# A change to a kernel

A Trainium2 kernel in raw Bass. Each change is traced through the code before it is run; then its result is given, and at the end why.

## The inputs

From the reference program:

~~~python
kernel_name = 'mk_adj_preln_d2_adj_r2_659172'
_drawn_inputs = setup_inputs
def setup_inputs(seed: int=0):
    np.random.seed(seed)
    _w = jnp.asarray
    def _rec_inputs():
        import jax
        import jax.numpy as jnp
        _gk = jax.random.key(seed)
        x = -0.0005207 + 1.001 * jax.random.normal(jax.random.fold_in(_gk, 1), (8192, 128), jnp.float32)
        _a = jax.random.bernoulli(jax.random.fold_in(_gk, 2), 0.00195312, (8192, 8192))
        _a = jnp.logical_or(_a, jnp.swapaxes(_a, -1, -2))
        _a = jnp.logical_or(_a, jnp.eye(8192, dtype=bool))
        _af = _a.astype(jnp.float32)
        adj = _af
        return (x, adj)
    x, adj = _rec_inputs()
    def _L0_gnn_setup():
        import jax, jax.numpy as jnp
        import numpy as np
        N = 4096
        D = 128
        ALPHA = 0.2
        NEG_INF = -9000000000000000.0
        key = jax.random.key(seed)
        k1, k2, k3, k4, k5, k6 = jax.random.split(key, 6)
        inputs = jax.random.normal(k1, (N, D), dtype=jnp.float32)
        adj = (jax.random.uniform(k2, (N, N)) < 32.0 / N).astype(jnp.float32)
        adj = jnp.maximum(adj, jnp.eye(N, dtype=jnp.float32))
        cmt_weight = jax.random.uniform(k3, (N, 1), dtype=jnp.float32)
        W = jax.random.normal(k4, (D, D), dtype=jnp.float32) * (1.0 / np.sqrt(D))
        a1 = jax.random.normal(k5, (D, 1), dtype=jnp.float32) * 0.1
        a2 = jax.random.normal(k6, (D, 1), dtype=jnp.float32) * 0.1
        return {'inputs': inputs, 'adj': adj, 'cmt_weight': cmt_weight, 'W': W, 'a1': a1, 'a2': a2}
    _L0_gnn_all = _L0_gnn_setup()
    _L0_gnn_in = {k: v for k, v in _L0_gnn_all.items() if k in ('cmt_weight', 'W', 'a1', 'a2')}
    del _L0_gnn_all
    def _L1_gnn_setup():
        import jax, jax.numpy as jnp
        import numpy as np
        N = 10000
        D = 128
        F = 128
        K = F // 8
        key = jax.random.key(seed)
        k1, k2, k3, k4, k5 = jax.random.split(key, 5)
        h = jax.random.normal(k1, (N, D), dtype=jnp.float32)
        adj = jax.random.uniform(k2, (N, N), dtype=jnp.float32)
        W1 = jax.random.normal(k3, (D, K), dtype=jnp.float32) * 0.05
        W2 = jax.random.normal(k4, (K, D, F), dtype=jnp.float32) * 0.05
        b = jax.random.normal(k5, (K, F), dtype=jnp.float32) * 0.05
        return {'h': h, 'adj': adj, 'W1': W1, 'W2': W2, 'b': b}
    _L1_gnn_all = _L1_gnn_setup()
    _L1_gnn_in = {k: v for k, v in _L1_gnn_all.items() if k in ('W1', 'W2', 'b')}
    del _L1_gnn_all
    return {'x': x, 'adj': adj, 'L0_gnn_cmt_weight': _L0_gnn_in['cmt_weight'], 'L0_gnn_W': _L0_gnn_in['W'], 'L0_gnn_a1': _L0_gnn_in['a1'], 'L0_gnn_a2': _L0_gnn_in['a2'], 'L1_gnn_W1': _L1_gnn_in['W1'], 'L1_gnn_W2': _L1_gnn_in['W2'], 'L1_gnn_b': _L1_gnn_in['b']}
def setup_inputs(seed=0):
    import zlib
    import numpy as np
    out = dict(_drawn_inputs(seed))
    spreads = {}
    factors = {'L0_gnn_a1': 6.427, 'L1_gnn_b': 6.357}
    for name, (base, spread) in spreads.items():
        noise = np.random.default_rng([zlib.crc32(name.encode()), seed]).standard_normal(out[name].shape)
        drawn = base * np.exp(spread * noise) if base else spread * noise
        out[name] = jnp.asarray(drawn.astype(out[name].dtype))
    for name, factor in factors.items():
        out[name] = (out[name] * factor).astype(out[name].dtype)
    return out
~~~

## The kernel

This version passes the check below. Parts that the changes do not touch are left out, as marked.

~~~python
from contextlib import ExitStack
import concourse.bass as bass
from concourse import mybir
FP32 = mybir.dt.float32
BF16 = mybir.dt.bfloat16
FP32R = mybir.dt.float32r
U8 = mybir.dt.uint8
U32 = mybir.dt.uint32
ALU = mybir.AluOpType
ACT = mybir.ActivationFunctionType
AX = mybir.AxisListType
EPS = 1e-5
SLOPE = 0.2
EDGE = 64.0
def build(nc, x, adj, W, a1, a2, W1, W2, b, out):
    N, D = x.shape
    K = W1.shape[1]
    P = 128
    T = 8
    BLK = P * T
    NB = N // BLK
    NT = NB * T
    C = T // 2
    HB = 512
    IT = NB // 2
    HT = T // 2
    assert NB == T and BLK == 2 * HB and D == P
# ... lines 28 to 37 stand in the diff
    credit_d = nc.dram_tensor("credit_d", [1, P], FP32).ap()
    ctx = ExitStack()
    with ctx:
        def sb(name, shape, dt=FP32):
            return ctx.enter_context(nc.sbuf_tensor(name, shape, dt))
        def bank(name):
            return ctx.enter_context(nc.psum_tensor(name, [P, HB], FP32))
        def sem(name):
            return ctx.enter_context(nc.semaphore(name))
        adj_sb = sb("adj_sb", [P, 4, HT * BLK])
        wh_mask = sb("wh_mask", [P, NT * (D + 2) + BLK * T // 2])
        mt = sb("mt", [P, 2, Y, BLK])
        msgs_at = nc.sbuf_base - 4 * (NT * (D + 2) + BLK * T // 2 + C * BLK)
        msgs = nc.alloc_sbuf_tensor_at("msgs", [P, NT, 2, D], FP32R, offset=msgs_at)
        mask32 = sb("mask32", [P, 2, 2, BLK], FP32R)
        p_sb = sb("p_sb", [P, 4, BLK])
        prod = sb("prod", [P, K, D])
        zb = sb("zb", [P, 2, BLK])
        ut = sb("ut", [P, T, D + 1])
        small = sb("small", [P, HB + D])
# ... lines 58 to 60 left out
        ident = sb("ident", [P, P])
# ... lines 62 to 65 left out
        xt = sb("xt", [P, T, D])
# ... lines 67 to 77 left out
        bcol = sb("bcol", [P, NT])
        qcol = sb("qcol", [P, NT])
        zcol = sb("zcol", [P, NT])
# ... lines 81 to 85 left out
        hsum = sb("hsum", [P, 2 * NB])
        hsum1 = sb("hsum1", [P, 1])
        whsum = sb("whsum", [P, D])
        den = sb("den", [P, T])
        empty = sb("empty", [P, T])
        rden = sb("rden", [P, T])
        whx = wh_mask[:, 0:NT * (D + 2)].rearrange("p (n f) -> p n f", f=D + 2)
        wh = whx[:, :, 0:D]
        fcol = whx[:, :, D:D + 2]
        w_sb = wx_sb[:, 0:D]
        wa = wx_sb[:, D:D + 2]
# ... lines 97 to 107 stand in the diff
        hT4 = p_sb[:, 2, :].rearrange("p (s n) -> p s n", s=2)
        stat8 = p_sb[:, 3, 0:NT * 6].rearrange("p (t s) -> p t s", s=6)
        mv8 = p_sb[:, 3, NT * 6:NT * 8].rearrange("p (t s) -> p t s", s=2)
        std8 = p_sb[:, 3, NT * 8:NT * 9]
        rstd8 = p_sb[:, 3, NT * 9:NT * 10]
        masks = adj_sb[:, :, :].rearrange("p s n -> p (s n)").bitcast(U8)\
            .rearrange("p (s i y n b) -> p s i y n b", s=4, i=2, y=Y, b=4)
        masks_w = adj_sb[:, :, :].rearrange("p s n -> p (s n)")\
# ... lines 116 to 123 stand in the diff
        hw_ps = [bank("hw_ps0"), bank("hw_ps1")]
        u_ps = ot_ps[2]
        h_ps = bank("h_ps")
        zbf = zb[:, :, :].rearrange("p s n -> p (s n)")
        acc_ps = [*mt_ps, *ot_ps[0:2]]
        y_ps = [*hw_ps, u_ps, h_ps]
        ROW = D + 1
        GROUPS = [(0, 3), (3, 6), (6, 8)]
        NODE = h_ps[:, D:D + K]
        BIAS = h_ps[:, D + K:D + K + D]
        par_in = sem("par_in")
        w2_in = sem("w2_in")
        x_in = [sem(f"x_in{i}") for i in range(NB)]
        consts = sem("consts")
        setup_pe = sem("setup_pe")
        setup_act = sem("setup_act")
# ... lines 140 to 152 left out
        z0_copied = sem("z0_copied")
        z_stored = sem("z_stored")
        zb_in = sem("zb_in")
        adj_in = [sem(f"adj_in{q}") for q in range(4)]
# ... lines 157 to 166 left out
        xt_in = sem("xt_in")
# ... lines 168 to 196 left out
        out_stored = sem("out_stored")
# ... lines 198 to 206 left out
        def dve_count(first, t, ib):
            return sum(on_dve(first, v, h) for v in range(NT) for h in range(2) if (v, h) <= (t, ib))
        def act_count(first, t, ib):
            return sum(not on_dve(first, v, h) for v in range(NT) for h in range(2) if (v, h) <= (t, ib))
        first_dve = dve_count(True, NT, 0)
        first_act = act_count(True, NT, 0)
        def ends_block(jg):
            return isinstance(jg, int) and jg == IT - 1
        def attention_loop(eng, turn, start_block=None, end_block=None, alone=False):
            def one_block(ib, finish, last):
# ... lines 217 to 219 left out
                    turn(ib * IT, ib, 0, finish, False)
                with eng.Fori(1 if alone or not finish else 0, IT - 1) as jg:
                    turn(ib * IT + jg, ib, jg, finish, False)
                turn(ib * IT + IT - 1, ib, IT - 1, finish, last)
                if end_block:
                    end_block(ib)
            one_block(0, False, False)
            with eng.Fori(0, NB - 2) as before:
                one_block(before + 1, True, False)
            one_block(NB - 1, True, True)
        @block.sync
# ... lines 231 to 238 stand in the diff
                n = 2 * i + p
                block = maskT_d[bass.ds(2 * jg + p, 1), bass.ds(ib, 1), :, :, :, :]
                sp.wait_ge(squared, n + 1)
                sp.sem_inc(past_sp, 1)
                for a in range(A):
                    sp.dma_start(block[:, :, :, :, a, :].rearrange("j i y (x s) w -> (j i s) (y x) w", s=SQ),
                                 sq[a * SQ:(a + 1) * SQ, :, :]).then_inc(sq_stored, 16)
                sp.wait_ge(sq_stored, 16 * A * (n + 1))
                sp.sem_inc(past_sp, 1)
                sp.wait_ge(p_ready, READY + T * (n - 1))
                sp.sem_inc(past_sp, 1)
                sp.dma_start(mt[:, p, :, :], block.rearrange("j i y p a w -> (j i p) y (a w)")).then_inc(mt_in[p], 16)
            def turn(i, ib, jg, finish, last):
                for p in range(2):
# ... lines 253 to 262 stand in the diff
                        turn_back(i - 1, ib - 1, IT - 1, p)
            attention_loop(sp, turn, alone=True)
            for p in range(2):
                turn_back(NB * IT - 1, NB - 1, IT - 1, p)
            for q in range(4):
                sp.wait_ge(adj_cast[q], NB * IT)
            def load_messages(s):
                sp.dma_start(msgs[:, s * T:(s + 1) * T, :, :].rearrange("p n c f -> p (n c f)").bitcast(FP32),
                             msg_d[:, s * T:(s + 1) * T, :].rearrange("p n f -> p (n f)").bitcast(FP32))\
                  .then_inc(msgs_in[s], 16)
            def load_masks(ii, s):
                q = s % 4
                if isinstance(ii, int) and s >= 4:
                    sp.wait_ge(conv_dve, dve_count(True, (s - 3) * T - 1, 1))
                    sp.wait_ge(conv_act, act_count(True, (s - 3) * T - 1, 1))
                elif not isinstance(ii, int):
                    sp.wait_ge(conv_dve, first_dve + (ii - 1) * NT + (s - 3) * T)
                    sp.sem_inc(past_sp, 1)
                    done = act_count(True, (s + 5) * T - 1, 1) if s < 4 else first_act + (s - 3) * T
                    sp.wait_ge(conv_act, (ii - 1) * NT + done)
                    sp.sem_inc(past_sp, 1)
                sp.dma_start(masks_w[:, q, :, :],
                             maskT_d[s, bass.ds(2 * ii, 2), :, :, :, :].rearrange("i y p a w -> p (i y) (a w)"))\
                  .then_inc(masks_in[q], 16)
            def load_kept(ii):
                sp.wait_ge(out_ready, ii * 4 + 4)
                sp.dma_start(keeps[:, :, :], keep_d[:, bass.ds(2 * T * ii, 2 * T), :]).then_inc(keeps_in, 16)
            for s in range(4):
                load_masks(0, s)
            for r in range(4):
                sp.wait_ge(p_used[r], 4 * NB * IT)
            for s in range(NB - 1):
                sp.wait_ge(kept, (s + 1) * T + 2)
# ... lines 296 to 299 left out
            with sp.Fori(0, NB // 2 - 1) as before:
                for s in range(NB):
                    load_masks(before + 1, s)
                sp.wait_ge(kept, NT + 2)
                load_kept(before + 1)
        @block.gpsimd
        def _(pool):
            pool.sem_inc(prod_read, 1)
            pool.sem_inc(kept, 1)
            pool.memset(ident[:, :], 0.0).then_inc(consts, 1)
            pool.memset(ident16[:, :], 0.0).then_inc(consts, 1)
            pool.wait_ge(consts, 2)
            for m in (ident, ident16):
# ... lines 313 to 321 left out
            def confirm(p, count):
                pool.wait_ge(msg_out[p], 16 * count)
                pool.wait_ge(keep_out[p], 16 * count)
                pool.sem_inc(kept, 1)
# ... lines 326 to 333 left out
            def finish_tile(p, u, m):
# ... lines 335 to 340 left out
                pool.sem_inc(past_pool, 1)
                pool.tensor_copy(high, msg32[:, :]).then_inc(cut_step, 1)
                pool.wait_ge(cut_step, 2 * m + 1)
                pool.tensor_tensor(low, msg32[:, :], high.bitcast(FP32), ALU.subtract).then_inc(cut_step, 1)
                pool.wait_ge(cut_step, 2 * m + 2)
                pool.sem_inc(past_pool, 1)
                pool.dma_start(msg_d[:, bass.ds(m, 1), :].bitcast(FP32), msg[:, p:p + 1, :].bitcast(FP32))\
                    .then_inc(msg_out[p], 16)
                pool.wait_ge(node_copied, 2 * m + 3)
                pool.wait_ge(xn_done, m + 1)
                pool.sem_inc(past_pool, 1)
# ... lines 352 to 358 stand in the diff
            for i in range(2, NB):
                rows = wh[:, T * i:T * (i + 1), :]
                pool.tensor_tensor(rows, rows, bcol[:, T * i:T * (i + 1)].unsqueeze(2).to_broadcast([P, T, D]),
                                   ALU.mult).then_inc(wh_scaled2, 1)
            pool.wait_ge(z_stored, 16)
            def start_block(ib, last):
                if not last:
                    if not (isinstance(ib, int) and ib == 0):
                        pool.wait_ge(zb_in, 16 * ib)
                    pool.wait_ge(p_ready, READY + T * NB * ib)
                    load_z(ib + 1)
            def finish_block(ib):
                with pool.Fori(0, IT) as jg:
                    for p in range(2):
                        u = ib * IT + jg
# ... lines 374 to 381 left out
            pool.wait_ge(sq_stored, 16 * A * NB * NB)
            for mi in range(T):
# ... lines 384 to 386 left out
                else:
                    pool.wait_ge(keep_out[1 - p], 16 * (u + 1))
                    pool.sem_inc(kept, 1)
# ... lines 390 to 401 left out
            pool.sem_inc(kept, 1)
        @block.scalar
        def _(act):
            act.dma_start(w_sb[:, :], W).then_inc(par_in, 16)
            act.dma_start(a12[:, 0:1], a1).then_inc(par_in, 16)
            act.dma_start(a12[:, 1:2], a2).then_inc(par_in, 16)
            act.dma_start(b_sb[:, :], b).then_inc(par_in, 16)
            act.dma_start(wcat[:, K * D:K * D + K], W1).then_inc(par_in, 16)
            act.sem_inc(node_copied, 1)
            act.sem_inc(hw_scaled[0], 1)
            act.sem_inc(hw_scaled[1], 1)
            act.wait_ge(setup_pe, 2)
            act.activation(tr_sb[:, :], u_ps[:, 0:D], ACT.Copy).then_inc(setup_act, 1)
            act.activation(w1T, u_ps[0:K, D:2 * D], ACT.Copy).then_inc(setup_act, 1)
            act.wait_ge(setup_pe, 4)
# ... lines 417 to 423 stand in the diff
                   .then_inc(std8_done, 1)
            def project(i):
                for g in range(2):
                    act.wait_ge(xnT_done, 2 * i + g + 1)
                    if i:
                        act.wait_ge(wh_done, 3 * (i - 1) + 2 + g)
                    act.activation(hT4[:, g, :], mt_ps[g][:, :], ACT.Relu,
                                   accum_out=hsum[:, 2 * i + g:2 * i + g + 1]).then_inc(hT_done, 1)
                for g, (t0, t1) in enumerate(GROUPS):
                    act.wait_ge(wh_done, 3 * i + g + 1)
# ... lines 434 to 440 stand in the diff
                ins = act.activation(m8[:, t:t + HT // 2, :].rearrange("p t n -> p (t n)"),
                                     adj_sb[:, q, part * (HT // 2) * BLK:(part + 1) * (HT // 2) * BLK], ACT.Copy,
                                     scale=EDGE)
                if part == 1:
                    ins.then_inc(adj_cast[q], 1)
            deviation(0)
            for i in range(NB):
                if i + 1 < NB:
                    deviation(i + 1)
                project(i)
                if 1 <= i <= 4:
                    cast((i - 1) // 2, (i - 1) % 2, 1)
            for q in (2, 3):
                for part in range(2):
                    cast(q, part, 1)
            act.wait_ge(setup_dve, 13)
            act.activation(zcol[:, :], zcol[:, :], ACT.Exp, scale=1.0 - SLOPE).then_inc(setup_act, 1)
            act.activation(qcol[:, :], fcol[:, :, 1], ACT.Exp, bias=shifts[:, 1:2], scale=SLOPE - 1.0)\
               .then_inc(setup_act, 1)
# ... lines 460 to 473 stand in the diff
            def finish_tile(k, p, u, m, t, pb, relu_done=False):
                if k == 1:
                    act.wait_ge(mv_done, m + 2)
                    act.activation(std[:, :], mv[:, 1:2], ACT.Sqrt, bias=eps[:, :]).then_inc(std_done, 1)
                if k == 2:
                    if not relu_done:
                        relu_h(m)
                    act.wait_ge(node_done, m + 1)
                    act.activation(node[:, :], NODE, ACT.Copy).then_inc(node_copied, 1)
                    act.wait_ge(kept, m + 1)
                    act.activation(keep[:, p, D:2 * D], BIAS, ACT.Copy).then_inc(node_copied, 1)
                    act.wait_ge(node_copied, 2 * m + 3)
                    act.wait_ge(prod_read, m + 1)
                if k >= 2:
                    for g in ((0, 1) if k == 2 else (2, 3)):
                        act.wait_ge(hw_done, 4 * m + g + 1)
                        for j in range(4):
                            head = 4 * g + j
                            ins = act.activation(prod[:, head, :], hw_ps[g % 2][:, j * D:(j + 1) * D], ACT.Copy,
                                                 scale=node[:, head:head + 1])
# ... lines 494 to 501 stand in the diff
                    act.wait_ge(den_read, ib)
                for h, (t0, t1) in enumerate(GROUPS):
                    if h < 2:
                        act.wait_ge(ot_done, 2 * ib + h + 1)
                    else:
                        act.wait_ge(p_used[3], 4 * IT * (ib + 1))
                    act.activation(ut[:, t0:t1, :].rearrange("p t f -> p (t f)"),
                                   ot_ps[h][:, 0:(t1 - t0) * ROW], ACT.Copy).then_inc(ot_copied, 1)
            def turn(i, ib, jg, finish, last):
                for p in range(2):
                    n = 2 * i + p
                    for k in range(C):
                        if ends_block(jg) and p == 1 and k == 2:
                            load_xt(ib)
                        if ends_block(jg) and p == 1 and k == 3:
                            copy_sums(ib)
                        if k < 2 and not last:
                            for part in range(2):
                                cast(2 * p + k, part, i + 2)
                        if finish:
                            u = i - IT
                            finish_tile(k, p, u, 2 * u + p, 2 * jg + p, ib - 1)
            attention_loop(act, turn)
            def convert(ii, first, t):
                s, r = t // T, t % 2
                for ib in range(2):
                    if not on_dve(first, t, ib):
# ... lines 529 to 535 stand in the diff
                act.wait_ge(y_turned, 4 * ii + 4)
                act.activation(yT[:, 2 * ib * HB:(2 * ib + 1) * HB], acc_ps[2 * ib][:, :], ACT.Copy, scale=1.0 / EDGE)\
# ... lines 538 to 545 stand in the diff
                mi, at = t // PERIOD, t % PERIOD
                if mi < T:
                    m = (NB - 1) * T + mi
                    u, p = (NB - 1) * IT + mi // 2, mi % 2
                    if at == 0:
                        finish_tile(1, p, u, m, mi, NB - 1)
                    elif at == 3:
                        relu_h(m)
                    elif at == 4:
                        finish_tile(2, p, u, m, mi, NB - 1, True)
                    elif at == 6:
                        finish_tile(3, p, u, m, mi, NB - 1)
                if t >= 2:
                    convert(0, True, t)
            act.wait_ge(prod_read, NT + 1)
            with act.Fori(1, NB // 2) as ii:
                for t in range(NT):
                    convert(ii, False, t)
                    if t == 0:
                        take_bank(ii - 1, 0)
                        take_bank(ii - 1, 1)
                    if t in (10, 16):
                        store_out(ii - 1, t == 16)
            for h in range(2):
# ... lines 570 to 576 stand in the diff
            pe.sem_inc(y_turned, 4)
            def idle_run(count):
                for _ in range(count):
                    pe.matmul(hw_ps[0][:, :], zeros16[:, :], zeros16[:, :].unsqueeze(1).to_broadcast([P, 4, P]),
                              start=True, stop=True)
            pe.wait_ge(consts, 7)
            idle_run(24)
            pe.wait_ge(par_in, 80)
            pe.transpose(u_ps[:, 0:D], w_sb[:, :], ident[:, :]).then_inc(setup_pe, 1)
            pe.transpose(u_ps[0:K, D:2 * D], wcat[:, K * D:K * D + K], ident[:, :]).then_inc(setup_pe, 1)
            pe.wait_ge(setup_act, 2)
            pe.matmul(h_ps[:, 0:2], tr_sb[:, :], a12[:, :], start=True, stop=True).then_inc(setup_pe, 1)
            pe.matmul(h_ps[:, D:2 * D], w1T, b_sb[:, :], start=True, stop=True).then_inc(setup_pe, 1)
            pe.wait_ge(setup_act, 4)
            def turn_x(i, g):
# ... lines 592 to 594 left out
                for j in range(4):
                    ins = pe.transpose(mt_ps[g][:, j * D:(j + 1) * D], xn8[:, i % 2, 4 * g + j, :], ident[:, :])
                ins.then_inc(xnT_done, 1)
            def project(i):
                for g, (t0, t1) in enumerate(GROUPS):
                    if i:
                        pe.wait_ge(wh_copied, 3 * (i - 1) + g + 1)
                    for t in range(t0, t1):
# ... lines 603 to 605 left out
                        if t == t1 - 1:
# ... lines 607 to 617 left out
            pe.wait_ge(hT_done, 2 * NB)
            pe.wait_ge(setup_dve, 4)
            pe.transpose(h_ps[0:2, 0:P], ext[:, :], ident[:, :]).then_inc(setup_pe, 1)
            pe.wait_ge(setup_dve, 6)
            pe.matmul(h_ps[:, HB // 2:HB // 2 + 2], ones[0:2, :], extd[:, :], start=True, stop=True)\
              .then_inc(setup_pe, 1)
            pe.wait_ge(setup_act, 5)
            for t in range(T):
                ins = pe.matmul(hw_ps[t // 4][:, t % 4 * P:(t % 4 + 1) * P], zcol[:, t:t + 1].to_broadcast([P, P]),
                                ident[:, :], start=True, stop=True)
                if t % 4 == 3:
# ... lines 629 to 634 stand in the diff
                    pe.matmul(h_ps[:, D:D + K + D], hT[:, :], wcat[:, K * D:], start=True, stop=True)\
                      .then_inc(node_done, 1)
                if k >= 2:
                    for g in ((0, 1) if k == 2 else (2, 3)):
                        pe.wait_ge(hw_scaled[g % 2], 2 * m + g // 2 + 1)
                        pe.matmul(hw_ps[g % 2][:, :], hT[:, :], wcat[:, g * HB:(g + 1) * HB], start=True, stop=True)\
                          .then_inc(hw_done, 1)
            def finish_turn_h(m):
                pe.wait_ge(xn_done, m + 1)
                pe.wait_ge(node_copied, 2 * m + 1)
                pe.transpose(h_ps[:, 0:D], xn[:, :], ident[:, :]).then_inc(hps_done, 1)
# ... lines 646 to 652 left out
            def turn(i, ib, jg, finish, last):
                if not finish and not (isinstance(jg, int) and jg == 0):
                    pe.wait_ge(wh_scaled2, NB - 2)
                for p in range(2):
                    n = 2 * i + p
                    m = 2 * (i - IT) + p
                    for k in range(C):
                        for b_ in range(2):
                            r = 2 * (k % 2) + b_
                            pe.wait_ge(p_ready, READY + 2 * (C * n + k) + b_ + 1)
                            end = ends_block(jg) and p == 1 and k == C - 1 and b_ == 1
                            rows = whx[:, bass.ds((2 * jg + p) * T + 2 * k + b_, 1), 0:ROW].rearrange("p t f -> p (t f)")
# ... lines 665 to 671 stand in the diff
                            if finish and k == 2 and b_ == 0:
                                finish_turn_h(m)
                        if finish:
                            finish_tile(k, m, ib - 1)
            attention_loop(pe, turn, start_block)
            def turn_result(ii):
                pe.wait_ge(y_act, 2 * ii + 2)
                pe.wait_ge(y_dve, 2 * ii + 2)
                pe.wait_ge(out_ready, 4 * ii + 4)
# ... lines 681 to 687 stand in the diff
                    s, r = t // T, t % 2
                    if s == NB - 1:
                        pe.wait_ge(cut_step, 2 * t + 2)
                    elif t % T == 0:
                        pe.wait_ge(msgs_in[s], 16)
                    for ib in range(2):
                        if t == 0 and not first:
                            pe.wait_ge(y_act, 2 * (ii - 1) + ib + 1)
                            pe.wait_ge(y_dve, 2 * (ii - 1) + ib + 1)
                        if first and on_dve(first, t, ib):
                            pe.wait_ge(conv_dve, dve_count(True, t, ib))
                        elif first:
                            pe.wait_ge(conv_act, act_count(True, t, ib))
                        elif on_dve(first, t, ib):
                            pe.wait_ge(conv_dve, first_dve + (ii - 1) * NT + t + 1)
                        else:
                            pe.wait_ge(conv_act, first_act + (ii - 1) * NT + t + 1)
                        pe.sem_inc(past_pe, 1)
                        for c in range(2):
                            for h in range(2):
                                ins = pe.matmul(acc_ps[2 * ib + h][:, :], msgs[:, t, c, :],
                                                mask32[:, r, ib, h * HB:(h + 1) * HB],
                                                start=t == 0 and c == 0, stop=t == NT - 1 and c == 1)
# ... lines 711 to 728 left out
        def _(dve):
            dve.sem_inc(mv_done, 1)
            dve.sem_inc(out_ready, 4)
            dve.sem_inc(p_ready, READY)
            def statistics(i):
                dve.wait_ge(x_in[i], 16 * Y)
                for n in range(T * i, T * (i + 1)):
                    ins = dve.bn_stats(stat8[:, n, :], wh[:, n, :])
# ... lines 737 to 741 left out
            def norm(i):
# ... lines 743 to 747 left out
                for t in range(T):
                    n = T * i + t
                    ins = dve.tensor_scalar(xn8[:, i % 2, t, :], wh[:, n, :], mv8[:, n, 0:1], rstd8[:, n:n + 1],
# ... lines 751 to 757 left out
            def turn_squares(n, p, count):
                for h in range(2):
                    dve.wait_ge(adj_cast[2 * p + h], count)
                if not (isinstance(n, int) and n == 0):
                    dve.wait_ge(sq_stored, 16 * A * n)
                dve.transpose(sq_t, m8w).then_inc(squared, 1)
            turn_squares(0, 0, 1)
            dve.wait_ge(wh_copied, 3 * NB)
            dve.sem_inc(setup_dve, 1)
# ... lines 767 to 770 left out
            dve.wait_ge(setup_pe, 5)
            dve.tensor_reduce(ext2[:, :], h_ps[0:2, 0:P], AX.X, ALU.max).then_inc(setup_dve, 1)
            dve.wait_ge(setup_dve, 5)
            dve.tensor_scalar(extd[:, :], ident[0:2, 0:2], ext2[:, 0:1], None, ALU.mult).then_inc(setup_dve, 1)
            dve.wait_ge(setup_pe, 6)
            dve.tensor_copy(gmm[:, :], h_ps[:, HB // 2:HB // 2 + 2]).then_inc(setup_dve, 1)
# ... lines 777 to 782 left out
            dve.tensor_scalar(zcol[:, :], fcol[:, :, 0], gmm[:, 0:1], shifts[:, 2:3], ALU.add, ALU.min)\
               .then_inc(setup_dve, 1)
            dve.tensor_scalar(hrep[:, :], ones[:, :], hsum1[:, :], None, ALU.mult).then_inc(setup_dve, 1)
            dve.wait_ge(setup_act, 7)
            for i in range(2):
                rows = wh[:, T * i:T * (i + 1), :]
                dve.tensor_tensor(rows, rows, bcol[:, T * i:T * (i + 1)].unsqueeze(2).to_broadcast([P, T, D]),
                                  ALU.mult).then_inc(wh_scaled, 1)
            dve.tensor_copy(whx[:, :, D], bcol[:, :]).then_inc(wh_scaled, 1)
            dve.wait_ge(setup_act, 7)
            def finish_tile(k, p, u, m, t, pb):
                x1 = keep[:, p, 0:D]
                if k == 0:
                    dve.wait_ge(den_read, pb + 1)
                    dve.scalar_tensor_tensor(att[:, :], whsum[:, :], empty[:, bass.ds(t, 1)],
                                             ut[:, bass.ds(t, 1), 0:D].rearrange("p t f -> p (t f)"),
                                             ALU.mult, ALU.add).then_inc(u_read, 1)
                elif k == 1:
                    dve.wait_ge(u_read, m + 1)
# ... lines 802 to 808 stand in the diff
                    dve.wait_ge(x1_step, 3 * m + 2)
                    dve.bn_stats(stat[:, :], x1).then_inc(x1_step, 1)
                    dve.wait_ge(x1_step, 3 * m + 3)
                    dve.sem_inc(past_dve, 1)
                    dve.bn_aggr(mv[:, :], stat[:, :]).then_inc(mv_done, 1)
                elif k == 2:
                    dve.wait_ge(std_done, m + 1)
                    dve.reciprocal(rstd[:, :], std[:, :]).then_inc(rstd_done, 1)
                    dve.wait_ge(rstd_done, m + 1)
                    dve.wait_ge(hps_done, m + 1)
                    dve.tensor_scalar(xn[:, :], x1, mv[:, 0:1], rstd[:, :], ALU.subtract, ALU.mult)\
                       .then_inc(xn_done, 1)
            def weigh(n, i, ib, p, k, b_, tile):
# ... lines 822 to 828 stand in the diff
                    n = 2 * i + p
                    u = i - IT
                    for k in range(C):
                        tile = (2 * jg + p) * T + 2 * k
                        if k == 0 and not (last and p == 1):
                            turn_squares(n + 1, 1 - p, i + 1 + p)
                        if k == 0:
                            dve.wait_ge(mt_in[p], 16 * (i + 1))
                        weighed = p == 0 and k == 0 and isinstance(jg, int) and jg == 0
                        if not weighed:
                            weigh(n, i, ib, p, k, 0, tile)
                        if finish and k < 3:
                            finish_tile(k, p, u, 2 * u + p, 2 * jg + p, ib - 1)
                        if not weighed:
                            weigh(n, i, ib, p, k, 1, tile)
            def start_weights(ib):
                if isinstance(ib, int) and ib == 0:
                    dve.wait_ge(z0_copied, 2)
                else:
                    dve.wait_ge(zb_in, 16 * ib)
                dve.wait_ge(mt_in[0], 16 * (IT * ib + 1))
                for b_ in range(2):
                    weigh(NB * ib, IT * ib, ib, 0, 0, b_, 0)
            def convert(ii, first, t):
                s, r = t // T, t % 2
                for ib in range(2):
                    if on_dve(first, t, ib):
# ... lines 856 to 862 stand in the diff
                    start_weights(ib + 1)
                else:
                    for t in range(2):
                        convert(0, True, t)
                dve.wait_ge(ot_copied, 3 * ib + 3)
                dve.tensor_scalar(empty[:, :], ut[:, :, D], 0.0, None, ALU.is_equal).then_inc(den_step, 1)
                dve.wait_ge(den_step, 2 * ib + 1)
                dve.scalar_tensor_tensor(den[:, :], empty[:, :], float(N), ut[:, :, D], ALU.mult, ALU.add)\
                   .then_inc(den_step, 1)
                dve.wait_ge(den_step, 2 * ib + 2)
                dve.reciprocal(rden[:, :], den[:, :]).then_inc(den_read, 1)
            start_weights(0)
            attention_loop(dve, turn, None, end_block, alone=True)
            def take_bank(ii, ib):
                h = 2 * ib + 1
                dve.wait_ge(conv_used[1][ib], (ii + 1) * (NT // 2))
                dve.wait_ge(y_turned, 4 * ii + 4)
                dve.tensor_scalar(yT[:, h * HB:(h + 1) * HB], acc_ps[h][:, :], 1.0 / EDGE, None, ALU.mult)\
                   .then_inc(y_dve, 1)
            def add_rows(ii, g):
# ... lines 883 to 889 stand in the diff
                dve.wait_ge(y_step, 4 * ii + g + 1)
                dve.scalar_tensor_tensor(rows, rows, 0.0, keeps[:, 4 * g:4 * g + 4, 0:D], ALU.max, ALU.add)\
                   .then_inc(out_ready, 1)
            def finish_last(mi, steps):
                for k in steps:
                    finish_tile(k, mi % 2, (NB - 1) * IT + mi // 2, (NB - 1) * T + mi, mi, NB - 1)
            finish_last(0, (0, 1))
            for t in range(NT):
                mi, at = t // PERIOD, t % PERIOD
                if at == 1 and mi < T:
                    finish_last(mi, (2,))
# ... lines 901 to 904 left out
            dve.wait_ge(prod_read, NT + 1)
            with dve.Fori(1, NB // 2) as ii:
                for t in range(NT):
# ... lines 908 to 917 left out
_INS = ["x", "adj", "L0_gnn_W", "L0_gnn_a1", "L0_gnn_a2", "L1_gnn_W1", "L1_gnn_W2", "L1_gnn_b"]
def kernel(**inputs):
# ... lines 920 to 924 left out
    for name in _INS:
        a = _np.ascontiguousarray(inputs[name])
        arrays[f"in_{name}_dram"] = a
        args.append(nc.dram_tensor(f"in_{name}_dram", a.shape, mybir.dt.from_np(a.dtype), kind="ExternalInput").ap())
    shape = inputs["x"].shape
    args.append(nc.dram_tensor("out_0_dram", shape, FP32, kind="ExternalOutput").ap())
# ... lines 931 to 933 left out
~~~

## The check

Each version is built for the chip and then run in the instruction-level simulator with its race detector on. The run must end, and the outputs must be finite and agree with the reference within bounds. A version can fail by a data race, a semaphore race, a deadlock, NaN or inf, wrong values, a read of memory that it has not written, or a refusal by the build. The simulator fills memory that was never written with NaN and refuses most reads of bytes that still belong to an earlier tile.

## Change 1, to the kernel above

~~~diff
--- before.py
+++ after.py
@@ -28,10 +28,10 @@
     SQ = 32
     A = P // SQ
     Y = T // 4
-    adj_v = adj.rearrange("(i y p b) n -> i p y b n", y=Y, p=P, b=4)
-    x_v = x.rearrange("(i y p b) f -> i p y (b f)", y=Y, p=P, b=4)
-    out_v = out.rearrange("(i y p b) f -> i p y (b f)", y=Y, p=P, b=4)
-    zrow_d = nc.dram_tensor("zrow_d", [NB, P, T], FP32).ap()
+    adj_v = adj.rearrange("(i t r a) n -> i a r t n", t=T, r=SQ, a=A)
+    x_v = x.rearrange("(i y p b) f -> i y p b f", y=Y, p=P, b=4)
+    out_v = out.rearrange("(i y p b) f -> i y p b f", y=Y, p=P, b=4)
+    zrow_d = nc.dram_tensor("zrow_d", [NT, P], FP32).ap()
     maskT_d = nc.dram_tensor("maskT_d", [NB, NB, Y, P, A, T * SQ], FP32).ap()
     msg_d = nc.dram_tensor("msg_d", [P, NT, 2 * D], FP32R).ap()
     keep_d = nc.dram_tensor("keep_d", [P, NT, 2 * D], FP32).ap()
@@ -97,11 +97,12 @@
         m8 = wh_mask[:, NT * (D + 2):NT * (D + 2) + BLK * T // 4].bitcast(U8).rearrange("p (t n) -> p t n", t=T)
         m8w = wh_mask[:, NT * (D + 2):NT * (D + 2) + BLK * T // 4].rearrange("p (t c s) -> p t c s", t=T, s=SQ)
         sq = wh_mask[:, NT * (D + 2) + BLK * T // 4:].rearrange("p (c w) -> p c w", w=T * SQ)
-        sq_t = wh_mask[:, NT * (D + 2) + BLK * T // 4:].rearrange("p (c r t) -> p t c r", t=T, r=SQ)
+        sq_t = wh_mask[:, NT * (D + 2) + BLK * T // 4:].rearrange("p (c t r) -> p t c r", t=T, r=SQ)
         mtb = mt[:, :, :, :].rearrange("p s y n -> p (s y n)").bitcast(U8)\
             .rearrange("p (s y n b) -> p s y n b", s=2, y=Y, b=4)
         tr_sb = small[:, 0:D]
         hrep = small[:, D:2 * D]
+        zT = small[0:NT, 2 * D:3 * D]
         b_sb = small[0:K, 3 * D:4 * D]
         w1T = small[0:K, HB:HB + D]
         xn8 = p_sb[:, 0:2, :].rearrange("p s (t f) -> p s t f", f=D)
@@ -116,8 +117,6 @@
             .rearrange("p (s i w) -> p s i w", s=4, w=BLK)
         keeps = p_sb[:, :, :].rearrange("p s (n f) -> p (s n) f", f=2 * D)
         yT = prod[:, :, :].rearrange("p k f -> p (k f)")
-        yT_t = yT.rearrange("p (i c t) -> p i t c", i=2, t=T)
-        p_t = p_sb[:, :, :].rearrange("p s (c t) -> p s t c", t=T)
         outs = zb[:, :, :].rearrange("p s (n f) -> p (s n) f", f=D)
         mt_ps = [bank("mt_ps0"), bank("mt_ps1")]
         ot_ps = [bank("ot_ps0"), bank("ot_ps1"), bank("ot_ps2")]
@@ -231,8 +230,7 @@
         def _(sp):
             for i in range(NB):
                 for y in range(Y):
-                    sp.dma_start(wh[:, i * T + 4 * y:i * T + 4 * (y + 1), :],
-                                 x_v[i, :, y, :].rearrange("p (b f) -> p b f", f=D)).then_inc(x_in[i], 16)
+                    sp.dma_start(wh[:, i * T + y:(i + 1) * T:Y, :], x_v[i, y]).then_inc(x_in[i], 16)
             sp.dma_start(wcat[:, 0:K * D].rearrange("c (k f) -> c k f", f=D),
                          W2.rearrange("k c f -> c k f")).then_inc(w2_in, 16)
             def turn_back(i, ib, jg, p):
@@ -253,10 +251,11 @@
                     for h in range(2):
                         q = 2 * p + h
                         sp.wait_ge(adj_cast[q], i)
-                        sp.dma_start(adj_sb[:, q, :].rearrange("p (b n) -> p b n", n=BLK),
-                                     adj_v[bass.ds(ib, 1), :, h, :, bass.ds((2 * jg + p) * BLK, BLK)]
-                                     .rearrange("i p b n -> (i p) b n"))\
-                          .then_inc(adj_in[q], 16)
+                        for a in range(A):
+                            sp.dma_start(adj_sb[a * SQ:(a + 1) * SQ, q, :].rearrange("r (t n) -> r t n", n=BLK),
+                                         adj_v[bass.ds(ib, 1), a, :, h * HT:(h + 1) * HT,
+                                               bass.ds((2 * jg + p) * BLK, BLK)].rearrange("i r t n -> (i r) t n"))\
+                              .then_inc(adj_in[q], 16)
                     if not isinstance(jg, int) or jg > 0:
                         turn_back(i - 1, ib, jg - 1, p)
                     elif not (isinstance(ib, int) and ib == 0):
@@ -352,7 +351,7 @@
                 pool.dma_start(keep_d[:, bass.ds(m, 1), :], keep[:, p:p + 1, :]).then_inc(keep_out[p], 16)
             def load_z(ib):
                 pool.dma_start(zbf[:, bass.ds((ib % 2) * BLK, BLK)],
-                               zrow_d[bass.ds(ib, 1), :, :].rearrange("i p t -> (i p t)").partition_broadcast(P))\
+                               zrow_d[bass.ds(ib * T, T), :].rearrange("t p -> (t p)").partition_broadcast(P))\
                     .then_inc(zb_in, 16)
             pool.wait_ge(wh_copied, 3 * NB)
             pool.wait_ge(setup_act, 7)
@@ -417,7 +416,7 @@
             act.activation(wa[:, :], h_ps[:, 0:2], ACT.Copy).then_inc(setup_act, 1)
             act.activation(wcat[:, K * D + K:], h_ps[:, D:2 * D], ACT.Copy).then_inc(setup_act, 1)
             act.wait_ge(consts, 7)
-            act.sem_inc(out_stored, 32)
+            act.sem_inc(out_stored, 32 * Y)
             def deviation(i):
                 act.wait_ge(mv8_done, i + 1)
                 act.activation(std8[:, T * i:T * (i + 1)], mv8[:, T * i:T * (i + 1), 1], ACT.Sqrt, bias=eps[:, :])\
@@ -434,7 +433,7 @@
                     act.activation(whx[:, T * i + t0:T * i + t1, :].rearrange("p t f -> p (t f)"),
                                    ot_ps[g][:, 0:(t1 - t0) * (D + 2)], ACT.Copy).then_inc(wh_copied, 1)
             def cast(q, part, count):
-                act.wait_ge(adj_in[q], 16 * count)
+                act.wait_ge(adj_in[q], 16 * A * count)
                 if part == 0 and q % 2 == 0 and not (q == 0 and isinstance(count, int) and count == 1):
                     act.wait_ge(squared, 2 * (count - 1) + q // 2)
                 t = q % 2 * HT + part * (HT // 2)
@@ -460,14 +459,13 @@
             act.activation(bcol[:, :], fcol[:, :, 1], ACT.Exp, bias=shifts[:, 0:1]).then_inc(setup_act, 1)
             for h in range(2):
                 act.wait_ge(z0_done, h + 1)
-                act.activation(zb[:, 0, :].rearrange("p (c t) -> p t c", t=T)[:, h * 4:(h + 1) * 4, :],
-                               hw_ps[h][:, :].rearrange("p (t c) -> p t c", t=4), ACT.Copy).then_inc(z0_copied, 1)
+                act.activation(zbf[:, h * HB:(h + 1) * HB], hw_ps[h][:, :], ACT.Copy).then_inc(z0_copied, 1)
             act.activation(std[:, :], eps[:, :], ACT.Sqrt)
-            act.wait_ge(setup_act, 7)
-            act.wait_ge(setup_pe, 7)
+            act.wait_ge(setup_pe, 8)
             act.activation(whsum[:, :], h_ps[:, 0:D], ACT.Copy).then_inc(setup_act, 1)
-            act.dma_start(zrow_d.rearrange("i p t -> p i t"), zcol[:, :].rearrange("p (i t) -> p i t", t=T))\
-                .then_inc(z_stored, 16)
+            act.activation(zT[:, :], h_ps[0:NT, D:D + P], ACT.Copy).then_inc(setup_act, 1)
+            act.wait_ge(setup_act, 9)
+            act.dma_start(zrow_d, zT[:, :]).then_inc(z_stored, 16)
             def relu_h(m):
                 act.wait_ge(hps_done, m + 2)
                 act.activation(hT[:, :], h_ps[:, 0:D], ACT.Relu).then_inc(h_done, 1)
@@ -494,8 +492,8 @@
                         ins.then_inc(hw_scaled[g % 2], 1)
             def load_xt(pb):
                 act.wait_ge(mv_done, T * pb + 1)
-                act.dma_start(xt[:, :, :].rearrange("p (y b) f -> p y (b f)", y=Y),
-                              x_v[bass.ds(pb, 1)].rearrange("i p y w -> (i p) y w")).then_inc(xt_in, 16)
+                for y in range(Y):
+                    act.dma_start(xt[:, y:T:Y, :], x_v[bass.ds(pb, 1), y].rearrange("i p b f -> (i p) b f")).then_inc(xt_in, 16)
             def copy_sums(ib):
                 if not (isinstance(ib, int) and ib == 0):
                     act.wait_ge(u_read, T * ib)
@@ -529,7 +527,7 @@
                         act.wait_ge(masks_in[s % 4], 16 * (ii * (NB // 4) + s // 4 + 1))
                         if not (first and t < 2):
                             act.wait_ge(conv_used[r][ib], ii * (NT // 2) + t // 2)
-                        act.activation(mask32[:, r, ib, :], masks[:, s % 4, ib, t % T // 4, :, t % 4], ACT.Copy)\
+                        act.activation(mask32[:, r, ib, :], masks[:, s % 4, ib, t % Y, :, t % T // Y], ACT.Copy)\
                            .then_inc(conv_act, 1)
             def take_bank(ii, ib):
                 act.wait_ge(conv_used[1][ib], (ii + 1) * (NT // 2))
@@ -538,8 +536,9 @@
                    .then_inc(y_act, 1)
             def store_out(ii, h):
                 act.wait_ge(out_ready, 4 * ii + 2 * h + 6)
-                act.dma_start(out_v[bass.ds(2 * ii + h, 1)].rearrange("i p y w -> (i p) y w"),
-                              outs[:, h * T:(h + 1) * T, :].rearrange("p (y b) f -> p y (b f)", y=Y)).then_inc(out_stored, 16)
+                for y in range(Y):
+                    act.dma_start(out_v[bass.ds(2 * ii + h, 1), y].rearrange("i p b f -> (i p) b f"),
+                                  outs[:, h * T + y:(h + 1) * T:Y, :]).then_inc(out_stored, 16)
             for t in range(2):
                 convert(0, True, t)
             for t in range(NT):
@@ -570,7 +569,7 @@
                 take_bank(NB // 2 - 1, h)
             for h in range(2):
                 store_out(NB // 2 - 1, h)
-            act.wait_ge(out_stored, 16 * NB + 32)
+            act.wait_ge(out_stored, 16 * Y * NB + 32 * Y)
         @block.tensor
         def _(pe):
             pe.sem_inc(hps_done, 1)
@@ -629,6 +628,7 @@
                     ins.then_inc(z0_done, 1)
             pe.wait_ge(setup_dve, 13)
             pe.matmul(h_ps[:, 0:D], hrep[:, :], w_sb[:, :], start=True, stop=True).then_inc(setup_pe, 1)
+            pe.transpose(h_ps[0:NT, D:D + P], zcol[:, :], ident[:, :]).then_inc(setup_pe, 1)
             def finish_tile(k, m, pb):
                 if k == 2:
                     pe.wait_ge(h_done, m + 1)
@@ -665,7 +665,7 @@
                             for h, (t0, t1) in enumerate(GROUPS):
                                 for t in range(t0, t1):
                                     ins = pe.matmul(ot_ps[h][:, (t - t0) * ROW:(t - t0 + 1) * ROW],
-                                                    p_t[:, r, t, :], rows, start=False, stop=end and t == t1 - 1)
+                                                    p_sb[:, r, t * P:(t + 1) * P], rows, start=False, stop=end and t == t1 - 1)
                                 if end and h < 2:
                                     ins.then_inc(ot_done, 1)
                             ins.then_inc(p_used[r], 1)
@@ -681,7 +681,7 @@
                 for g in range(4):
                     for j in range(4):
                         ins = pe.transpose(y_ps[g][:, j * P:(j + 1) * P],
-                                           yT_t[:, g // 2, 4 * (g % 2) + j, :], ident[:, :])
+                                           yT[:, (4 * g + j) * P:(4 * g + j + 1) * P], ident[:, :])
                     ins.then_inc(y_turned, 1)
             def gather(ii, first):
                 for t in range(NT):
@@ -802,7 +802,7 @@
                     dve.tensor_scalar(att[:, :], att[:, :], rden[:, bass.ds(t, 1)], 0.0, ALU.mult, ALU.max)\
                        .then_inc(x1_step, 1)
                     dve.wait_ge(x1_step, 3 * m + 1)
-                    dve.wait_ge(xt_in, 16 * (pb + 1))
+                    dve.wait_ge(xt_in, 16 * Y * (pb + 1))
                     dve.wait_ge(kept, m + 1)
                     dve.tensor_tensor(x1, att[:, :], xt[:, bass.ds(t, 1), :].rearrange("p t f -> p (t f)"), ALU.add)\
                        .then_inc(x1_step, 1)
@@ -822,7 +822,7 @@
                 r = 2 * (k % 2) + b_
                 dve.wait_ge(p_used[r], 4 * i + 2 * p + k // 2)
                 dve.scalar_tensor_tensor(p_sb[:, r, :], zbf[:, bass.ds((ib % 2) * BLK, BLK)],
-                                         qcol[:, bass.ds(tile + b_, 1)], mtb[:, p, k // 2, :, 2 * (k % 2) + b_],
+                                         qcol[:, bass.ds(tile + b_, 1)], mtb[:, p, b_, :, k],
                                          ALU.max, ALU.mult).then_inc(p_ready, 1)
             def turn(i, ib, jg, finish, last):
                 for p in range(2):
@@ -856,7 +856,7 @@
                         dve.wait_ge(masks_in[s % 4], 16 * (ii * (NB // 4) + s // 4 + 1))
                         if not (first and t < 2):
                             dve.wait_ge(conv_used[r][ib], ii * (NT // 2) + t // 2)
-                        dve.tensor_copy(mask32[:, r, ib, :], masks[:, s % 4, ib, t % T // 4, :, t % 4])\
+                        dve.tensor_copy(mask32[:, r, ib, :], masks[:, s % 4, ib, t % Y, :, t % T // Y])\
                            .then_inc(conv_dve, 1)
             def end_block(ib):
                 if not (isinstance(ib, int) and ib == NB - 1):
@@ -883,7 +883,7 @@
                 rows = outs[:, 4 * g:4 * g + 4, :]
                 if g == 0:
                     dve.wait_ge(keeps_in, 16 * (ii + 1))
-                    dve.wait_ge(out_stored, 32 * ii + 32)
+                    dve.wait_ge(out_stored, 32 * Y * (ii + 1))
                 dve.wait_ge(y_turned, 4 * ii + g + 5)
                 dve.tensor_tensor(rows, y_ps[g][:, :].rearrange("p (n f) -> p n f", f=D),
                                   keeps[:, 4 * g:4 * g + 4, D:2 * D], ALU.add).then_inc(y_step, 1)
~~~

### Trace

1. Hunks, in order.
- `adj_v`, `x_v`, `out_v`, `zrow_d`: new node order; `zrow_d` becomes [64,128].
- `sq_t`: free order (c t r) instead of (c r t). New `zT = small[0:NT, 2*D:3*D]`.
- `yT_t`, `p_t` removed.
- `wh` load: step-2 tile slice, `x_in` count unchanged.
- `adj_sb` load: four 32-partition DMAs, `adj_in[q]` +64 per load.
- `load_z`: rows of `zrow_d`.
- `out_stored` seed 64. `cast` waits 64*count.
- z0 copy contiguous; wait on `setup_pe` 8; new `zT` copy (`setup_act` 9); DMA of `zT`.
- `load_xt`, `store_out`: Y=2 DMAs each; waits on `xt_in` and `out_stored` rescaled.
- `masks[...]` and `mtb[...]` indices; `p_sb` and `yT` contiguous slices; new PE transpose into `h_ps[0:64,128:256]`.

2. Constants: N=8192, T=8, BLK=1024, NB=8, NT=64, C=4, HB=512, IT=4, HT=4, SQ=32, A=4, Y=2.

3. Source order. `x_v[i, y]` is [p,b,f], node y*512+4p+b within a block. It goes to `wh[:, i*T+y:(i+1)*T:Y, :]`: for i=0, y=1 tiles 1,3,5,7; for i=7, y=0 tiles 56,58,60,62. Four tiles against b=4, so shapes agree. Tile = y+2b at partition p. Two DMAs give 32 on `x_in[i]`, and `dve.wait_ge(x_in[i], 16 * Y)` is 32.

4. Do destination rows still meet their z values? `adj_v` puts row t*128+4r+a at partition a*32+r, slot t. Part h carries t=4h..4h+3, and `t = q % 2 * HT + part * (HT // 2)` in `cast` places them at m8 tiles 0..7.
The transpose `dve.transpose(sq_t, m8w)` works on 32x32 blocks of words: `sq_t[a*32+s, t, c, r]` gets the word at partition a*32+r, word column (c,s). Storage is c*256+t*32+r, and `sq` reads it as (c, w) with w=t*32+r. So the layouts agree.
The store maps c=(y x) and p=x*32+s. Word byte b then is column c*128+4s+b = y*512+4p+b, which is source tile y+2b, partition p, as in step 3.

5. The destination position is a*256+t*32+r, for node t*128+4r+a. In (y,p,b): y=t//4, p=(t%4)*32+r, b=a. Its tile is 2a+t//4, and tile*128+p = 256a+(t//4)*128+(t%4)*32+r = 256a+32t+r. Numeric test: t=5, r=3, a=2 gives node 654, that is y=1, p=35, b=2, tile 5, 5*128+35=675; position 512+160+3=675. So destination order is exactly tile-major.

6. Users of that order. z0: `hw_ps[t // 4]` holds z of tile t at t%4*128; the flat copy to `zbf[:, h*HB:...]` gives t*128+p. `load_z` flattens (t p) from rows ib*8..ib*8+7, the same. `p_sb[:, r, t * P:(t + 1) * P]` is destination tile t, in agreement.
`weigh` uses source tile 2k+b_: y=b_, b=k, matching `mtb[:, p, b_, :, k]`. In `convert`, t=13: 13%2=1 is y and 13%8//2=2 is b; 1+4=5=13%8. Both engines use the same index.

7. Back end. `yT` holds two destination blocks of 1024 tile-major; slice (4g+j) for g=3, j=3 is columns 1920:2048, tile 7 of block 1. `keeps` is in tile order. `store_out` sends `outs[:, h*T+y:(h+1)*T:Y]` as b=0..3 to `out_v[.., y]`, the inverse of step 3. `xt` uses the same map, so residual rows agree.

8. `adj_in`: can a wait pass on a mix of loads? Each load q adds 4*16=64; sync waits `adj_cast[q], i` before load i+1, and `adj_cast` follows `cast`, which waited for 64*i. At i=0: 0 then 64; middle i=15: 960 reached before any new load, target 1024; last i=31: 2048. No load overlaps another on one semaphore. The four DMAs write disjoint partitions 0-31 to 96-127 and all are counted before the read. The warning about shared DMA semaphores does not bite: the wait is the whole total.

9. Source shape of one adj DMA: after the integer a, [1,32,4,1024] becomes [32,4,1024]; destination [32,4,1024]. Partitions come from dim 0 alone. Legal.

10. `xt_in`: load pb adds 32, the wait is 32*(pb+1). `load_xt(pb)` waits `mv_done, T*pb+1`, with seed 1: all eight tiles of the preceding block have passed `bn_aggr`, which follows their read of `xt`. So the old loads and reads are finished.

11. `out_stored`: seed 64, each ii adds 2*2*16=64. `add_rows(ii)` waits 64*(ii+1): ii=0 passes on the seed; ii=3 needs 256 = seed + three rounds. Stores of round ii need `out_ready` of that round, so no later increment can help. The end wait is 32*8+64=320, seed plus eight calls of 32. Closed.

12. New PE transpose: `zcol` [128,64] to `h_ps[0:64,128:256]`, fp32 in PSUM with a 128x128 identity. `zcol` is final: `pe.wait_ge(setup_act, 5)` stands earlier and the fifth increment is its Exp. The older content of columns 128:256 was copied to `wcat` as increment 4. The `gmm` read of this bank ended before `setup_dve` 13, which PE awaits.
It follows the hrep matmul in the same bank. The Trainium skill, on PSUM, says starting a group clears bits over the zero region and not data; that finished single-matmul result at 0:128 stays readable.

13. Could ACT collide with PE in `h_ps`? `act.wait_ge(setup_pe, 8)` covers increments 7 and 8, the hrep matmul and the new transpose. The next PE writers are `finish_turn_h`, waiting `xn_done`, and the node matmul, waiting `h_done`. `xn_done` needs `std_done` from ACT, issued after `act.wait_ge(setup_act, 9)`, hence after both copies completed. Beyond the seeds, these cannot arrive early.

14. Removed `act.wait_ge(setup_act, 7)`: it covered the old DMA read of `zcol`. The DMA now reads `zT`, and `setup_act` 9 is the ninth increment (whsum 8, zT 9). `z_stored` is still one DMA, 16. PE reaches 8 without needing ACT beyond increment 7, so there is no cycle.

15. `zT` bytes: printed views of `small` are 0:128, 128:256, 384:512 and 512:640, so 256:384 is free among them. Lines 58 to 60 are left out; another view there is not shown. Any finish-phase writer would come after block 1 weights, whose `zb_in` follows `z_stored`. So the DMA's read is finished by then.

16. `whsum` users: ACT's later `ot_copied` follows it, and DVE waits on that through `den_read`. Unaffected.

17. Weighing. The permutation is consistent from load to store, and every rescaled count matches. The riskiest access is the new `h_ps[0:NT, D:D+P]` copy, closed by `setup_pe` 8 before and `setup_act` 9 after. The remaining risk is in hidden aliases of `small` and the builder's step slices. A pass is forecast.

Verdict before the run: it passes the check (chance of passing: 87 in 100).

### Result

The version passed the check. It also gave the right result on a Trainium2 chip.

## Why change 1 passed

A near version failed with a semaphore race:

~~~text
SemaphoreRace: DVE (I-9371) waits for semaphore $196 out_stored >= 64, which can be met by Activation (I-2935) (incremented it to 48), Activation (I-2940) (incremented it to 64) and also by Activation (I-2974) (incremented it to 80), Activation (I-2979) (incremented it to 96): on hardware the wait may pass after either.
~~~

From that version to this one:

~~~diff
--- before.py
+++ after.py
@@ -417,5 +417,5 @@
             act.activation(wcat[:, K * D + K:], h_ps[:, D:2 * D], ACT.Copy).then_inc(setup_act, 1)
             act.wait_ge(consts, 7)
-            act.sem_inc(out_stored, 32)
+            act.sem_inc(out_stored, 32 * Y)
             def deviation(i):
                 act.wait_ge(mv8_done, i + 1)
@@ -570,5 +570,5 @@
             for h in range(2):
                 store_out(NB // 2 - 1, h)
-            act.wait_ge(out_stored, 16 * NB + 32)
+            act.wait_ge(out_stored, 16 * Y * NB + 32 * Y)
         @block.tensor
         def _(pe):
@@ -884,5 +884,5 @@
                 if g == 0:
                     dve.wait_ge(keeps_in, 16 * (ii + 1))
-                    dve.wait_ge(out_stored, 32 * ii + 32)
+                    dve.wait_ge(out_stored, 32 * Y * (ii + 1))
                 dve.wait_ge(y_turned, 4 * ii + g + 5)
                 dve.tensor_tensor(rows, y_ps[g][:, :].rearrange("p (n f) -> p n f", f=D),
~~~

Doubling the stores could most easily have broken `out_stored`. `store_out` now issues Y=2 DMAs per call, so a round of two calls adds 4*16=64, where the kernel before the change added 32. The DVE rewrites `outs` in `add_rows`, and its only guard is the wait at g == 0.

In the near version the seed was 32 and the wait `32 * ii + 32`. At ii=1 it asks for 64, while round 0 climbs 48, 64, 80, 96. The message names exactly that: Activation increments to 48 and 64, and also to 80 and 96, can meet the wait. The DVE could then overwrite `outs` rows that a store still reads.

This version seeds 64 and waits `32 * Y * (ii + 1)`: at ii=1 that is 128 = 64 + 64, reached only when all four stores of round 0 have landed. The closing wait, 320, is the seed plus eight calls of 32; the near version's was 160 of a final 288.

The rule comes from the message (a wait that different increments can meet) and from the DMA page of the Trainium skill: an intermediate value does not tell which data has landed. The kernel before the change was safe because one DMA per call made 32 a whole round.

The trace in hindsight. The forecast was right. Step 11 decided it: seed 64, 64 per round, 256 at ii=3 and 320 at the end all recount correctly, and they are the counts that the near version gets wrong. Steps 3 to 7 establish the node permutation, and the right outputs bear it out. Step 17 ranked the `h_ps` copy as riskiest, while the near run shows the store count to be a sharp risk too. Step 15 rested on left-out lines for other views of `small`; the run reports no fault there, and the chip result was right.

To carry over. When one DMA per call is split into several, rescale the semaphore's seed, every wait inside the loop and the final wait by the new DMA count, so that each wait counts every increment that is ordered neither after the wait nor after the increments it counts.
